# A change to a kernel

A Trainium2 kernel in Tile for eight cores. Each change is traced through the code before it is run; then its result is given, and at the end why.

## The inputs

From the reference program:

~~~python
kernel_name = 'mk_macaron_d2_jaxref_r4_62ea2a'
~~~

The reference program's inputs, by name, type and shape, before any split over the cores:

~~~text
L0_attn_x: bfloat16 [2, 2048, 256]
L0_attn_Wq: bfloat16 [256, 256]
L0_attn_Wk: bfloat16 [256, 256]
L0_attn_Wv: bfloat16 [256, 256]
L0_attn_Wo: bfloat16 [256, 256]
L0_ffn_gate_w: bfloat16 [2, 256]
L0_ffn_w1: bfloat16 [2, 256, 1024]
L0_ffn_b1: bfloat16 [2, 1024]
L0_ffn_w2: bfloat16 [2, 1024, 256]
L0_ffn_b2: bfloat16 [2, 256]
L0_ffn_sw1: bfloat16 [256, 1024]
L0_ffn_sb1: bfloat16 [1024]
L0_ffn_sw2: bfloat16 [1024, 256]
L0_ffn_sb2: bfloat16 [256]
L1_attn_W_qkv: bfloat16 [256, 256]
L1_attn_W_o: bfloat16 [256, 256]
L1_ffn_w_gate: bfloat16 [704, 256]
L1_ffn_w_up: bfloat16 [704, 256]
L1_ffn_w_down: bfloat16 [256, 704]
~~~

## The kernel

This version passes the check below. Parts that the changes do not touch are left out, as marked.

~~~python
import concourse.bass as bass
from concourse import mybir
F32 = mybir.dt.float32
BF = mybir.dt.bfloat16
U16 = mybir.dt.uint16
I32 = mybir.dt.int32
ENGS = (mybir.EngineType.PE, mybir.EngineType.Activation, mybir.EngineType.DVE)
SAFE_NORM2 = 440.0
SHIFT = 40.0
A = mybir.AluOpType
AF = mybir.ActivationFunctionType
AX = mybir.AxisListType
PSUM = bass.MemoryType.PSUM
RG = [list(range(8))]
ALL8 = ("core_a", "core_b", "hbm")
def input_shard_spec():
    return {
        "L0_attn_x": (None, ALL8, None),
        "L1_ffn_w_gate": (ALL8, None),
        "L1_ffn_w_up": (ALL8, None),
        "L1_ffn_w_down": (ALL8, None),
    }
class K:
    def __init__(self, tc, ins, outs):
        self.tc, self.nc, self.ins, self.out = tc, tc.nc, ins, outs[0]
        self.flip = 0
        self.flag = [None, None]
    def evac(self, out, in_):
        self.flip ^= 1
        if self.flip:
            self.nc.vector.tensor_copy(out, in_)
        else:
            self.nc.scalar.copy(out, in_)
    def bcast(self, dst, src, pattern, rearrange=False):
        with self.tc.collective(replica_groups=RG, shared_outs=[dst], sems=1) as cc:
            (recv,) = cc.sems
            kw = {"rearrange": pattern} if rearrange else {"repeat": pattern}
            inc = cc.remote_dma_broadcast_einops(dst, src, remote_sem=recv, **kw)
            cc.wait_inc(recv, inc, acquire=[dst])
    def setup(self):
        nc, ins, cp = self.nc, self.ins, self.cp
        v, g = nc.vector, nc.gpsimd
        self.x = []
        for b in range(2):
            xb = cp.tile([128, 2, 256], BF, name=f"xin{b}")
            nc.sync.dma_start(out=xb[:], in_=ins["L0_attn_x"][b].rearrange("(t p) f -> p t f", p=128))
            self.x.append(xb)
        gw = cp.tile([128, 2, 256], BF, name="gw")
        nc.scalar.dma_start(out=gw[:], in_=ins["L0_ffn_gate_w"][:, :].unsqueeze(0).to_broadcast([128, 2, 256]))
        bl = cp.tile([24, 128], BF, name="bl")
        nc.scalar.dma_start(out=bl[0:8, :], in_=ins["L0_ffn_sb1"][:].rearrange("(c p) -> c p", p=128))
        nc.scalar.dma_start(out=bl[8:24, :], in_=ins["L0_ffn_b1"][:, :].rearrange("e (c p) -> (e c) p", p=128))
        self.w1 = cp.tile([128, 3, 2, 1024], BF, name="w1")
        self.w2 = cp.tile([128, 24, 256], BF, name="w2")
# ... lines 55 to 60 left out
        b2 = cp.tile([128, 3, 256], BF, name="b2")
# ... lines 62 to 64 left out
        for k, n in enumerate(("L0_attn_Wk", "L0_attn_Wv", "L0_attn_Wq", "L0_attn_Wo", "L1_attn_W_qkv", "L1_attn_W_o")):
            if k == 0:
                wt = self.wk.tile([128, 6, 512], BF, name="wt", tag="big", bufs=2)
# ... lines 68 to 70 left out
        wgu = cp.tile([88, 2, 256], BF, name="wgu")
        nc.sync.dma_start(out=wgu[:, 0], in_=ins["L1_ffn_w_gate"][:, :])
        nc.sync.dma_start(out=wgu[:, 1], in_=ins["L1_ffn_w_up"][:, :])
        wdn = cp.tile([32, 704], BF, name="wdn")
        nc.sync.dma_start(out=wdn[:], in_=ins["L1_ffn_w_down"][:, :])
        self.wgu_l, self.wdn_l = wgu, wdn
        idn = cp.tile([128, 128], BF, name="idn")
        g.memset(idn[:], 0.0)
        g.affine_select(idn[:], idn[:], pattern=[[-1, 128]], compare_op=A.not_equal, fill=1.0, base=0, channel_multiplier=1)
        self.idn = idn
        ex = cp.tile([128, 3], F32, name="ex")
        g.memset(ex[:], -0.5)
        g.memset(ex[:, 2:3], -SHIFT)
        self.ex = ex
        gd = cp.tile([128, 256], F32, name="gd")
        v.tensor_tensor(gd[:], gw[:, 1], gw[:, 0], A.subtract)
        self.gd = gd
        pb = self.psum("mB", BF)
        nc.tensor.transpose(pb[:, 0:24], bl[:], idn[0:24, 0:24])
        self.b1 = cp.tile([128, 24], F32, name="b1")
        v.tensor_copy(self.b1[:], pb[:, 0:24])
        hb = cp.tile([128, 256], F32, name="hb")
        g.tensor_tensor(hb[:], b2[:, 0], b2[:, 1], A.add)
        g.tensor_tensor(hb[:], hb[:], b2[:, 2], A.add)
        g.tensor_scalar(hb[:], hb[:], 0.5, None, A.mult)
        self.hb = hb
    def setup2(self):
        nc, cp = self.nc, self.cp
        v, g = nc.vector, nc.gpsimd
        cm = cp.tile([128, 128], BF, name="cm")
# ... lines 101 to 103 left out
        sm = cp.tile([128, 16, 17], BF, name="sm")
# ... lines 105 to 111 left out
        pm = cp.tile([128, 2], F32, name="pm")
        pmt = cp.tile([128, 8], F32, name="pmt")
# ... lines 114 to 119 left out
        tab = cp.tile([128, 8, 8], BF, name="tab")
# ... lines 121 to 124 left out
        w8 = cp.tile([128, 8], F32, name="w8")
        v.tensor_copy(w8[:], tab[:].rearrange("p a b -> p (a b)")[:, bass.ds(pid * 8, 8)])
        wi = cp.tile([128, 8, 128], BF, name="wi")
# ... lines 128 to 131 left out
        self.wkv = cp.tile([128, 2, 512], BF, name="wkv")
        self.wq = cp.tile([128, 2, 256], BF, name="wq")
        self.wo = cp.tile([128, 2, 256], BF, name="wo")
        self.wqkv1 = cp.tile([128, 2, 256], BF, name="wqkv1")
        self.wo1 = cp.tile([128, 2, 256], BF, name="wo1")
        dst = {
            "L0_attn_Wk": self.wkv[:, :, 0:256], "L0_attn_Wv": self.wkv[:, :, 256:512], "L0_attn_Wq": self.wq[:],
            "L0_attn_Wo": self.wo[:], "L1_attn_W_qkv": self.wqkv1[:], "L1_attn_W_o": self.wo1[:],
        }
# ... lines 141 to 148 left out
        wk = self.wk
        gq = wk.tile([88, 512], BF, name="gq", tag="ET", bufs=3)
        yield from self.quant(self.wgu_l[:].rearrange("p a b -> p (a b)"), gq[:], 88, 512)
        dq = wk.tile([32, 704], BF, name="dq", tag="ET", bufs=3)
        yield from self.quant(self.wdn_l[:], dq[:], 32, 704)
        gt = cp.tile([128, 4, 88], BF, name="gt")
# ... lines 155 to 158 left out
        dt = cp.tile([128, 6, 32], BF, name="dt")
        nc.gpsimd.memset(dt[:, 5], 0.0)
        p = self.psum("mB", BF)
        for k in range(6):
            n = 128 if k < 5 else 64
            nc.tensor.transpose(p[0:n, k * 32:k * 32 + 32], dq[:, k * 128:k * 128 + n], self.idn[0:32, 0:32])
        nc.vector.tensor_copy(dt[:, 0:5], p[:, 0:160].rearrange("p (a b) -> p a b", b=32))
        nc.vector.tensor_copy(dt[0:64, 5], p[0:64, 160:192])
        self.gT = cp.tile([128, 8, 4, 88], BF, name="gT")
        self.dT = cp.tile([128, 8, 6, 32], BF, name="dT")
        self.bcast(self.gT[:], gt[:], "R p a b -> S p R a b")
        self.bcast(self.dT[:], dt[:], "R p a b -> S p R a b")
        yield
    def psum(self, tag, dt=F32):
        bufs = {"mA": 3, "mB": 2, "tA": 2, "acc": 1}[tag]
        n = 512 if dt == F32 else 1024
        return self.ps.tile([128, n], dt, name="ps_" + tag, tag=tag, bufs=bufs)
    def quant(self, h, out, np_, n):
        nc, wk = self.nc, self.wk
        v = nc.vector
        nb = n // 16
        C = 1.5 * 2.0 ** 22
        blk = lambda ap: ap.rearrange("p (n k) -> p n k", k=16)
        am = wk.tile([128, nb], F32, name="q_am", bufs=2)[0:np_]
        v.tensor_reduce(am, blk(h), AX.X, A.max, apply_absolute_value=True)
        s = wk.tile([128, nb], F32, name="q_s", bufs=2)[0:np_]
        v.tensor_scalar(s, am, 1.0 / 6.0, 1e-12, A.mult, A.max)
        rs = wk.tile([128, nb], F32, name="q_rs", bufs=2)[0:np_]
        v.reciprocal(rs, s)
        ns = wk.tile([128, nb], F32, name="q_ns", bufs=2)[0:np_]
        v.tensor_scalar(ns, s, -1.0, None, A.mult)
        z = wk.tile([128, n], F32, name="q_z", bufs=2)[0:np_]
        v.tensor_tensor(blk(z), blk(h), rs.unsqueeze(2).to_broadcast([np_, nb, 16]), A.mult)
        y = wk.tile([128, n], BF, name="q_y", bufs=2)[0:np_]
        nc.scalar.mul(y, z, 2.0 ** 22)
        yield
        yi = y.bitcast(U16)
        v.tensor_scalar(yi, yi, 0x7F80, 0x0040, A.bitwise_and, A.bitwise_or)
        u = wk.tile([128, n], F32, name="q_u", bufs=2)[0:np_]
        v.scalar_tensor_tensor(u, y, C, z, A.max, A.add)
        d = wk.tile([128, n], BF, name="q_d", bufs=2)[0:np_]
        v.scalar_tensor_tensor(d, y, C, u, A.max, A.subtract)
        nc.gpsimd.tensor_tensor(blk(out), blk(d), ns.unsqueeze(2).to_broadcast([np_, nb, 16]), A.mult)
        yield
    def ln_stats(self, x):
        nc, wk = self.nc, self.wk
        st = wk.tile([128, 2, 6], F32, name="ln_st", bufs=2)
        mv = wk.tile([128, 2, 2], F32, name="ln_mv", bufs=4)
        ve = wk.tile([128, 2], F32, name="ln_ve", bufs=2)
        rs = wk.tile([128, 2], F32, name="ln_rs", bufs=4)
        for t in range(2):
            nc.vector.bn_stats(st[:, t], x[:, t])
            nc.vector.bn_aggr(mv[:, t], st[:, t])
        nc.vector.tensor_scalar(ve[:], mv[:, :, 1], 1e-5, None, A.add)
        nc.gpsimd.tensor_tensor(rs[:], ve[:], self.ex[:, 0:2], A.pow)
        return mv, rs
    def transpose2(self, dst, src, tag, eng="v"):
        nc = self.nc
        p = self.psum(tag, BF)
        for kc in range(2):
            for t in range(2):
                nc.tensor.transpose(p[:, kc * 256 + t * 128:kc * 256 + t * 128 + 128],
                                    src[:, t, kc * 128:kc * 128 + 128], self.idn[:])
        pv = p[:, 0:512].rearrange("p (a b) -> p a b", a=2)
        if eng == "v":
            nc.vector.tensor_copy(dst, pv)
        else:
            nc.scalar.copy(dst, pv)
    def ffn0(self, b):
        nc, wk = self.nc, self.wk
        v = nc.vector
        x = self.x[b]
        mv, rs = self.ln_stats(x)
        gs = wk.tile([128, 2], F32, name="gs", bufs=2)
        junk = wk.tile([128, 256], F32, name="junk", bufs=1)
        xT = wk.tile([128, 3, 2, 256], BF, name="xT", bufs=2)
        sc = wk.tile([128, 3, 2], F32, name="sc", bufs=2)
        def variant(e, r):
            xn = wk.tile([128, 2, 256], BF, name="xn", bufs=3)
            for t in range(2):
                v.tensor_scalar(xn[:, t], x[:, t], mv[:, t, 0:1], r[:, t:t + 1], A.subtract, A.mult)
            self.transpose2(xT[:, e], xn, "tA", "s" if e == 1 else "v")
        variant(0, rs)
        yield
        for t in range(2):
            v.scalar_tensor_tensor(junk[:], x[:, t], mv[:, t, 0:1], self.gd[:], A.subtract, A.mult, accum_out=gs[:, t:t + 1])
        v.scalar_tensor_tensor(sc[:, 2], gs[:], 0.0, rs[:], A.is_gt, A.mult)
        v.tensor_tensor(sc[:, 1], rs[:], sc[:, 2], A.subtract)
        variant(1, sc[:, 1])
        yield
        variant(2, sc[:, 2])
        yield
        xb = wk.tile([128, 2, 256], F32, name="xb", tag="xo", bufs=6)
        for t in range(2):
            nc.gpsimd.tensor_tensor(xb[:, t], x[:, t], self.hb[:], A.add)
        hT = wk.tile([128, 24, 256], BF, name="hT", tag="big", bufs=2)
        for e in range(3):
            for q in range(4):
                m = self.psum("mA")
                for j in range(2):
                    hc = q * 2 + j
                    for kc in range(2):
                        nc.tensor.matmul(m[:, j * 256:j * 256 + 256], self.w1[:, e, kc, hc * 128:hc * 128 + 128], xT[:, e, kc],
                                         start=kc == 0, stop=kc == 1)
                for j in range(2):
                    c = e * 8 + q * 2 + j
                    if j:
                        v.tensor_scalar(hT[:, c], m[:, 256:512], self.b1[:, c:c + 1], 0.0, A.add, A.max)
                    else:
                        nc.scalar.activation(hT[:, c], m[:, 0:256], AF.Relu, bias=self.b1[:, c:c + 1])
                yield
        xo = wk.tile([128, 2, 256], F32, name="xo", tag="xo", bufs=6)
        for t in range(2):
            a = self.psum("mA" if t else "acc")
            for c in range(24):
                nc.tensor.matmul(a[:, 0:256], hT[:, c, t * 128:t * 128 + 128], self.w2[:, c], start=c == 0, stop=c == 23)
                if c % 8 == 7:
                    yield
            v.scalar_tensor_tensor(xo[:, t], a[:, 0:256], 0.5, xb[:, t], A.mult, A.add)
        self.x[b] = xo
    def attn0(self, b):
        nc, wk = self.nc, self.wk
        v, s = nc.vector, nc.scalar
        x = self.x[b]
        mv, rs = self.ln_stats(x)
        xn = wk.tile([128, 2, 256], BF, name="xn", bufs=3)
        for t in range(2):
            v.tensor_scalar(xn[:, t], x[:, t], mv[:, t, 0:1], rs[:, t:t + 1], A.subtract, A.mult)
        xT = wk.tile([128, 2, 256], BF, name="xTa", bufs=2)
        self.transpose2(xT[:], xn, "mB", "s")
        yield
        ktok = wk.tile([128, 2, 256], BF, name="ktok", bufs=2)
        va = self.va[b]
        for t in range(2):
# ... lines 293 to 295 left out
            mn = wk.tile([128, 256], F32, name="mn1", bufs=2)
# ... lines 297 to 301 left out
        st = self.psum("mB")
        sb = wk.tile([128, 2, 272], BF, name="sb", bufs=2)
# ... lines 304 to 309 left out
        sg = wk.tile([128, 8, 272], BF, name="sg", tag="net", bufs=2)
        self.bcast(sg[:], sb[:, 1], "R p f -> S p R f")
        yield
        kT = wk.tile([128, 2, 256], BF, name="kT", bufs=2)
# ... lines 314 to 319 left out
        mn = wk.tile([128, 512], F32, name="mn", tag="mnx", bufs=2)
# ... lines 321 to 323 left out
        qT = wk.tile([128, 2, 256], BF, name="qT", bufs=2)
        v.scalar_tensor_tensor(qT[:].rearrange("p a b -> p (a b)"), m[:], 0.0, mn[:], A.max, A.add)
        qm = wk.tile([128, 2, 2, 256], BF, name="qm", bufs=2)
# ... lines 327 to 329 left out
        Am = wk.tile([128, 2, 4, 4, 128], BF, name="Am", tag="big", bufs=2)
# ... lines 331 to 347 left out
        pb = wk.tile([128, 272], BF, name="pb", bufs=2)
        s.copy(pb[:], pp[:, 0:272])
        yield
        xo = wk.tile([128, 2, 256], F32, name="xo", tag="xo", bufs=6)
        for t in range(2):
# ... lines 353 to 364 left out
            den = wk.tile([128, 16], F32, name="den", bufs=2)
            v.tensor_scalar(den[:], ov[:, :, 16], 1e-6, None, A.max)
            v.reciprocal(den[:], den[:])
            on = wk.tile([128, 256], BF, name="on", bufs=2)
# ... lines 369 to 372 left out
            yield
        self.x[b] = xo
    def proj_add(self, on, w, xin, xout, tag):
        nc, wk = self.nc, self.wk
        p = self.psum(tag, BF)
        for fc in range(2):
            nc.tensor.transpose(p[:, fc * 128:fc * 128 + 128], on[:, fc * 128:fc * 128 + 128], self.idn[:])
        oT = wk.tile([128, 256], BF, name="oT", bufs=2)
        nc.scalar.copy(oT[:], p[:, 0:256])
        m = self.psum(tag)
        for fc in range(2):
            nc.tensor.matmul(m[:, 0:256], oT[:, fc * 128:fc * 128 + 128], w[:, fc], start=fc == 0, stop=fc == 1)
        nc.vector.tensor_tensor(xout, m[:, 0:256], xin, A.add)
    def ffn1_tile(self, b, t, x, xT, xo, tg, last):
        nc, wk = self.nc, self.wk
        v, s = nc.vector, nc.scalar
        h = wk.tile([128, 704], F32, name="h", bufs=2)
        for ih in range(2):
            ms = [self.psum(tg), self.psum(tg)]
            for gu in range(2):
                for kc in range(2):
                    nc.tensor.matmul(ms[gu][:, 0:352].rearrange("p (r n) -> p r n", r=4), xT[:, kc, t * 128:t * 128 + 128],
                                     self.gT[:, ih * 4:ih * 4 + 4, gu * 2 + kc], start=kc == 0, stop=kc == 1)
            th = wk.tile([128, 352], F32, name="th", bufs=2)
            s.activation(th[:], ms[0][:, 0:352], AF.Tanh, scale=0.5)
            v.scalar_tensor_tensor(th[:], th[:], 1.0, ms[0][:, 0:352], A.add, A.mult)
            v.scalar_tensor_tensor(h[:, ih * 352:ih * 352 + 352], th[:], 0.5, ms[1][:, 0:352], A.mult, A.mult)
            yield
        hq = wk.tile([128, 704], BF, name="hq", bufs=2)
        yield from self.quant(h[:], hq[:], 128, 704)
        p = self.psum(tg, BF)
        for k in range(6):
            n = 128 if k < 5 else 64
            nc.tensor.transpose(p[0:n, k * 128:k * 128 + 128], hq[:, k * 128:k * 128 + n], self.idn[:])
        hqT = wk.tile([128, 6, 128], BF, name="hqT", bufs=2)
        s.copy(hqT[:, 0:5], p[:, 0:640].rearrange("p (a b) -> p a b", b=128))
        v.tensor_copy(hqT[0:64, 5], p[0:64, 640:768])
        yield
        m = self.psum(tg)
        for k in range(6):
            n = 128 if k < 5 else 64
            nc.tensor.matmul(m[:, 0:256].rearrange("p (r n) -> p r n", r=8), hqT[0:n, k], self.dT[0:n, :, k],
                             start=k == 0, stop=k == 5)
        v.scalar_tensor_tensor(xo[:, t], m[:, 0:256], 0.5, x[:, t], A.mult, A.add)
        if last:
            fin = wk.tile([128, 8, 256], BF, name="fin", tag="net", bufs=2)
            self.bcast(fin[:], xo[:, t], "R p f -> S p R f")
            nc.sync.dma_start(out=self.out[b].rearrange("(r t p) f -> p t r f", t=2, p=128)[:, t], in_=fin[:])
        yield
    def ffn1(self, b, last=False, tags=("mB", "mB")):
        nc, wk = self.nc, self.wk
        v, s = nc.vector, nc.scalar
        x = self.x[b]
        mv, rs = self.ln_stats(x)
        xo = wk.tile([128, 2, 256], BF if last else F32, name="xob" if last else "xo", tag="xob" if last else "xo",
                     bufs=2 if last else 6)
        xq = wk.tile([128, 2, 256], BF, name="xq", bufs=2)
        xf = wk.tile([128, 2, 256], F32, name="xf", tag="mnx", bufs=2)
        for t in range(2):
            v.tensor_scalar(xf[:, t], x[:, t], mv[:, t, 0:1], rs[:, t:t + 1], A.subtract, A.mult)
        yield
        yield from self.quant(xf[:].rearrange("p t f -> p (t f)"), xq[:].rearrange("p t f -> p (t f)"), 128, 512)
        xT = wk.tile([128, 2, 256], BF, name="xTa", bufs=2)
        self.transpose2(xT[:], xq, tags[0], "s")
        yield
        g0 = self.ffn1_tile(b, 0, x, xT, xo, tags[0], last)
        g1 = self.ffn1_tile(b, 1, x, xT, xo, tags[1], last)
        for st in range(9):
            if st < 6:
                next(g0)
            if st >= 2 + 0 and st - 2 < 6:
                next(g1)
            yield
        for g_ in (g0, g1):
            for _ in g_:
                pass
        self.x[b] = xo
    def attn1_in(self, b, tg="mB"):
        nc, wk = self.nc, self.wk
        v, s = nc.vector, nc.scalar
        x = self.x[b]
        mv, rs = self.ln_stats(x)
        xn = wk.tile([128, 2, 256], BF, name="xn", bufs=3)
        for t in range(2):
            v.tensor_scalar(xn[:, t], x[:, t], mv[:, t, 0:1], rs[:, t:t + 1], A.subtract, A.mult)
        xT = wk.tile([128, 2, 256], BF, name="xTa", bufs=2)
        self.transpose2(xT[:], xn, tg, "s")
        yield
        m = self.psum(tg)
        qs = wk.tile([128, 2, 256], BF, name="qs", bufs=2)
        for t in range(2):
            for kc in range(2):
                nc.tensor.matmul(m[:, t * 256:t * 256 + 256], xT[:, kc, t * 128:t * 128 + 128], self.wqkv1[:, kc],
                                 start=kc == 0, stop=kc == 1)
        s.copy(qs[:].rearrange("p a b -> p (a b)"), m[:])
        qr = wk.tile([128, 16, 32], BF, name="qr", bufs=2)
        self.bcast(qr[:].rearrange("p (r t) f -> p r t f", t=2), qs[:], "R p t (S f) -> S p R t f", rearrange=True)
        yield
        xp = self.xp[b]
        v.tensor_copy(xp[:].rearrange("p i (h d) -> p i h d", h=2)[:, :, :, 0:16], qr[:].rearrange("p i (h d) -> p i h d", h=2))
        for c in range(2):
            p = self.psum(tg, BF)
            for i in range(8):
                nc.tensor.transpose(p[0:64, i * 128:i * 128 + 128], xp[:, c * 8 + i], self.idn[:])
            v.tensor_copy(self.XT[b][0][0:16, c * 1024:c * 1024 + 1024], p[0:16, :])
            s.copy(self.XT[b][1][32:48, c * 1024:c * 1024 + 1024], p[32:48, :])
        self.guard(b, tg)
        yield
    def guard(self, b, tg):
        nc, wk = self.nc, self.wk
        v = nc.vector
        xh = self.xp[b][:].rearrange("p i (h d) -> p i h d", h=2)[:, :, :, 0:16]
        sq = wk.tile([128, 512], F32, name="sq", tag="mnx", bufs=2)
        sv = sq[:].rearrange("p (i h d) -> p i h d", i=16, h=2)
        v.tensor_tensor(sv, xh, xh, A.mult)
        n2 = wk.tile([128, 32], F32, name="n2", tag="junk", bufs=1)
        v.tensor_reduce(n2[:], sq[:].rearrange("p (a d) -> p a d", d=16), AX.X, A.add)
        mx = wk.tile([128, 1], BF, name="mx", tag="n1", bufs=2)
        v.tensor_reduce(mx[:], n2[:], AX.X, A.max)
        p = self.psum(tg, BF)
        nc.tensor.transpose(p[0:1, 0:128], mx[:], self.idn[:])
        m1 = wk.tile([1, 1], F32, name="m1", tag="n1", bufs=2)
        v.tensor_reduce(m1[:], p[0:1, 0:128], AX.X, A.max)
        fl = self.cp.tile([1, 1], I32, name=f"fl{b}")
        v.tensor_scalar(fl[:], m1[:], SAFE_NORM2, None, A.is_gt)
        self.flag[b] = nc.values_load(fl[0:1, 0:1], engines=ENGS, min_val=0, max_val=1)
    def attn1_safe(self, b, ao):
        nc, wk = self.nc, self.wk
        v, s = nc.vector, nc.scalar
        xp = self.xp[b]
        for h in range(2):
            XT = self.XT[b][h]
            for i in range(16):
                mx = wk.tile([128, 4], F32, name="smx", tag="den", bufs=2)
                q = XT[:, i * 128:i * 128 + 128]
                for c in range(4):
                    m = self.psum("mA")
                    nc.tensor.matmul(m[:], q, XT[:, c * 512:c * 512 + 512], start=True, stop=True)
                    v.tensor_reduce(mx[:, c:c + 1], m[:], AX.X, A.max)
                nm = wk.tile([128, 1], F32, name="snm", tag="n1", bufs=2)
                v.tensor_reduce(nm[:], mx[:], AX.X, A.max)
                v.tensor_scalar(nm[:], nm[:], -0.25, None, A.mult)
                a = self.psum("acc")
                for c in range(4):
                    m = self.psum("mA")
                    nc.tensor.matmul(m[:], q, XT[:, c * 512:c * 512 + 512], start=True, stop=True)
                    E = wk.tile([128, 512], BF, name="Eu", bufs=4)
                    s.activation(E[:], m[:], AF.Exp, scale=0.25, bias=nm[:])
                    p = self.psum("tA", BF)
                    for k in range(4):
                        nc.tensor.transpose(p[:, k * 128:k * 128 + 128], E[:, k * 128:k * 128 + 128], self.idn[:])
                    T = wk.tile([128, 512], BF, name="ETu", bufs=3)
                    v.tensor_copy(T[:], p[:, 0:512])
                    for k in range(4):
                        j = c * 4 + k
                        nc.tensor.matmul(a[:, 0:17], T[:, k * 128:k * 128 + 128], xp[:, j, h * 32:h * 32 + 17],
                                         start=j == 0, stop=j == 15)
                den = wk.tile([128, 1], F32, name="sden", tag="n1", bufs=2)
                v.reciprocal(den[:], a[:, 16:17])
                v.tensor_scalar(ao[:, i, h * 16:h * 16 + 16], a[:, 0:16], den[:], None, A.mult)
    def attn1(self, b):
        nc, wk = self.nc, self.wk
        v, s = nc.vector, nc.scalar
        xp = self.xp[b]
        blocks = [(i, j) for i in range(16) for j in range(i, 16)]
        groups = [blocks[k:k + 4] for k in range(0, 136, 4)]
        G = len(groups)
        units = [(h, k) for h in range(2) for k in range(G)]
        ao = wk.tile([128, 16, 32], BF, name="ao", bufs=2)
        V = lambda i, h: xp[:, i, h * 32:h * 32 + 17]
        acc = {}
        def pv(lhsT, h, src, dst):
            first = h not in acc
            if first:
                acc[h] = self.psum("acc")
            nc.tensor.matmul(acc[h][:, dst * 17:dst * 17 + 17], lhsT, V(src, h), start=first, stop=True,
                             skip_group_check=True)
        def scores(h, gr):
            XT = self.XT[b][h]
            m = self.psum("mA")
            k = 0
            while k < 4:
                i, j = gr[k]
                n = 1
                while k + n < 4 and gr[k + n][0] == i:
                    n += 1
                nc.tensor.matmul(m[:, k * 128:(k + n) * 128], XT[:, i * 128:i * 128 + 128],
                                 XT[:, j * 128:(j + n) * 128], start=True, stop=True, skip_group_check=True)
                k += n
            E = wk.tile([128, 512], BF, name="Eu", bufs=4)
            s.activation(E[:], m[:], AF.Exp, scale=0.25, bias=self.ex[:, 2:3])
            return E
        def part1(h, gr, E):
            p = self.psum("tA", BF)
            off = []
            for k, (i, j) in enumerate(gr):
                e = E[:, k * 128:k * 128 + 128]
                if i != j:
                    n = len(off)
                    nc.tensor.transpose(p[:, n * 128:n * 128 + 128], e, self.idn[:])
                    off.append((i, j))
                pv(e, h, i, j)
            T = wk.tile([128, 512], BF, name="ETu", bufs=3)
            if off:
                v.tensor_copy(T[:, 0:len(off) * 128], p[:, 0:len(off) * 128])
            return T, off
        def part2(h, T, off):
            for n, (i, j) in enumerate(off):
                pv(T[:, n * 128:n * 128 + 128], h, j, i)
        def finish(h):
            ov = acc[h][:, 0:272].rearrange("p (i d) -> p i d", d=17)
            den = wk.tile([128, 16], F32, name="den", bufs=2)
            v.reciprocal(den[:], ov[:, :, 16])
            v.tensor_tensor(ao[:, :, h * 16:h * 16 + 16], ov[:, :, 0:16], den[:].unsqueeze(2).to_broadcast([128, 16, 16]), A.mult)
        Es, Ts = {}, {}
        N = len(units)
        for k in range(N + 3):
            if k < N:
                Es[k] = scores(units[k][0], groups[units[k][1]])
            if 0 <= k - 2 < N:
                h, g_ = units[k - 2]
                Ts[k - 2] = part1(h, groups[g_], Es.pop(k - 2))
            if 0 <= k - 3 < N:
                h, g_ = units[k - 3]
                part2(h, *Ts.pop(k - 3))
                if g_ == G - 1:
                    finish(h)
            yield
        with self.tc.If(self.flag[b] > 0, preferred_fallthrough_block=False):
            self.attn1_safe(b, ao)
        ar = wk.tile([128, 2, 256], BF, name="ar", bufs=2)
        self.bcast(ar[:], ao[:], "R p (S t) f -> S p t (R f)", rearrange=True)
        self.ar = ar
        yield
    def attn1_out(self, b, tg="mB"):
        wk = self.wk
        ar = self.ar
        xo = wk.tile([128, 2, 256], F32, name="xo", tag="xo", bufs=6)
        for t in range(2):
            self.proj_add(ar[:, t], self.wo1, self.x[b][:, t], xo[:, t], tg)
            yield
        self.x[b] = xo
    def run(self):
        nc, tc = self.nc, self.tc
        with tc.tile_pool(name="cp", bufs=1) as cp, tc.tile_pool(name="wk", bufs=2) as wk, \
                tc.tile_pool(name="ps", bufs=1, space=PSUM) as ps:
            self.cp, self.wk, self.ps = cp, wk, ps
            self.setup()
            self.va = [cp.tile([128, 2, 16, 17], BF, name=f"va{b}") for b in range(2)]
            self.xp = [cp.tile([128, 16, 64], BF, name=f"xp{b}") for b in range(2)]
            self.XT = [[cp.tile([128, 2048], BF, name=f"XT{b}{h}") for h in range(2)] for b in range(2)]
            def chain(*gens):
                for g_ in gens:
                    yield from g_()
            def merge(*pairs):
                st = [[g_, n, 0] for g_, n in pairs]
                while st:
                    e = min(st, key=lambda q: (q[2] + 0.5) / q[1])
                    try:
                        next(e[0])
                        e[2] += 1
                    except StopIteration:
                        st.remove(e)
            def misc():
                for b in range(2):
                    nc.gpsimd.memset(self.va[b][:, :, :, 16:17], 1.0)
                yield
                for b in range(2):
                    nc.gpsimd.memset(self.xp[b][:], 0.0)
                    nc.gpsimd.memset(self.xp[b][:].rearrange("p i (h d) -> p i h d", h=2)[:, :, :, 16:17], 1.0)
                    for h in range(2):
                        nc.gpsimd.memset(self.XT[b][h][:], 0.0)
                    yield
            f0 = self.ffn0(0)
            for _ in range(3):
                next(f0)
            f1 = self.ffn0(1)
            merge((f0, 18), (chain(self.setup2, misc), 10))
            merge((f1, 21), (self.attn0(0), 15))
            merge((self.ffn0(0), 21), (self.attn0(1), 15))
            merge((self.ffn0(1), 21), (chain(lambda: self.ffn1(0), lambda: self.attn1_in(0)), 16))
            merge((self.attn1(0), 72), (chain(lambda: self.ffn1(1), lambda: self.attn1_in(1)), 16))
            merge((self.attn1(1), 72), (chain(lambda: self.attn1_out(0), lambda: self.ffn1(0, last=True)), 24))
            merge((chain(lambda: self.attn1_out(1), lambda: self.ffn1(1, last=True, tags=("mA", "mB"))), 20))
def kernel(tc, ins, outs):
    K(tc, ins, outs).run()
~~~

## The check

Each version is built for the chip and then run in the instruction-level simulator with its race detector on. The run must end, and the outputs must be finite and agree with the reference within bounds. A version can fail by a data race, a semaphore race, a deadlock, NaN or inf, wrong values, a read of memory that it has not written, or a refusal by the build. The simulator fills memory that was never written with NaN and refuses most reads of bytes that still belong to an earlier tile. Tile gives a tile its slot at its first write; tiles of one tag take their slots in the order in which the code first writes them, while other ready work may be reordered; a deadlock over slots is found when the kernel is built.

## Change 1, to the kernel above

~~~diff
--- before.py
+++ after.py
@@ -25,6 +25,8 @@
         self.tc, self.nc, self.ins, self.out = tc, tc.nc, ins, outs[0]
         self.flip = 0
         self.flag = [None, None]
+        self.ao = [None, None]
+        self.ar = {}
     def evac(self, out, in_):
         self.flip ^= 1
         if self.flip:
@@ -78,9 +80,10 @@
         g.memset(idn[:], 0.0)
         g.affine_select(idn[:], idn[:], pattern=[[-1, 128]], compare_op=A.not_equal, fill=1.0, base=0, channel_multiplier=1)
         self.idn = idn
-        ex = cp.tile([128, 3], F32, name="ex")
+        ex = cp.tile([128, 4], F32, name="ex")
         g.memset(ex[:], -0.5)
-        g.memset(ex[:, 2:3], -SHIFT)
+        g.memset(ex[:, 2:3], 0.5)
+        g.memset(ex[:, 3:4], -SHIFT)
         self.ex = ex
         gd = cp.tile([128, 256], F32, name="gd")
         v.tensor_tensor(gd[:], gw[:, 1], gw[:, 0], A.subtract)
@@ -170,35 +173,36 @@
         self.bcast(self.dT[:], dt[:], "R p a b -> S p R a b")
         yield
     def psum(self, tag, dt=F32):
-        bufs = {"mA": 3, "mB": 2, "tA": 2, "acc": 1}[tag]
+        bufs = 2
         n = 512 if dt == F32 else 1024
         return self.ps.tile([128, n], dt, name="ps_" + tag, tag=tag, bufs=bufs)
-    def quant(self, h, out, np_, n):
+    def quant(self, h, out, np_, n, sd=None, rs=None):
         nc, wk = self.nc, self.wk
         v = nc.vector
         nb = n // 16
-        C = 1.5 * 2.0 ** 22
         blk = lambda ap: ap.rearrange("p (n k) -> p n k", k=16)
+        rep = lambda ap: ap.unsqueeze(2).to_broadcast([np_, nb, 16])
         am = wk.tile([128, nb], F32, name="q_am", bufs=2)[0:np_]
         v.tensor_reduce(am, blk(h), AX.X, A.max, apply_absolute_value=True)
         s = wk.tile([128, nb], F32, name="q_s", bufs=2)[0:np_]
-        v.tensor_scalar(s, am, 1.0 / 6.0, 1e-12, A.mult, A.max)
-        rs = wk.tile([128, nb], F32, name="q_rs", bufs=2)[0:np_]
-        v.reciprocal(rs, s)
-        ns = wk.tile([128, nb], F32, name="q_ns", bufs=2)[0:np_]
-        v.tensor_scalar(ns, s, -1.0, None, A.mult)
+        if sd is None:
+            v.tensor_scalar(s, am, 1.0 / 6.0, 1e-12, A.mult, A.max)
+        else:
+            v.tensor_scalar(s, am, 1.0 / 6.0, sd, A.mult, A.max)
+        r = wk.tile([128, nb], F32, name="q_rs", bufs=2)[0:np_]
+        v.reciprocal(r, s)
+        if sd is not None:
+            v.tensor_scalar(s, s, rs, None, A.mult)
         z = wk.tile([128, n], F32, name="q_z", bufs=2)[0:np_]
-        v.tensor_tensor(blk(z), blk(h), rs.unsqueeze(2).to_broadcast([np_, nb, 16]), A.mult)
-        y = wk.tile([128, n], BF, name="q_y", bufs=2)[0:np_]
-        nc.scalar.mul(y, z, 2.0 ** 22)
-        yield
-        yi = y.bitcast(U16)
-        v.tensor_scalar(yi, yi, 0x7F80, 0x0040, A.bitwise_and, A.bitwise_or)
-        u = wk.tile([128, n], F32, name="q_u", bufs=2)[0:np_]
-        v.scalar_tensor_tensor(u, y, C, z, A.max, A.add)
-        d = wk.tile([128, n], BF, name="q_d", bufs=2)[0:np_]
-        v.scalar_tensor_tensor(d, y, C, u, A.max, A.subtract)
-        nc.gpsimd.tensor_tensor(blk(out), blk(d), ns.unsqueeze(2).to_broadcast([np_, nb, 16]), A.mult)
+        v.scalar_tensor_tensor(blk(z), blk(h), 64.0, rep(r), A.mult, A.mult)
+        m = wk.tile([128, n], BF, name="q_m", bufs=2)[0:np_]
+        v.tensor_scalar(m.bitcast(U16), z.bitcast(U16)[:, 1::2], 0x7F80, 0x0040, A.bitwise_and, A.bitwise_or)
+        v.tensor_scalar(m, m, 96.0, None, A.max)
+        yield
+        u = wk.tile([128, n], BF, name="q_u", bufs=2)[0:np_]
+        v.scalar_tensor_tensor(u, z, 1.0 / 64.0, m, A.mult, A.add)
+        v.tensor_tensor(u, u, m, A.subtract)
+        nc.gpsimd.tensor_tensor(blk(out), blk(u), rep(s), A.mult)
         yield
     def ln_stats(self, x):
         nc, wk = self.nc, self.wk
@@ -269,7 +273,7 @@
                 yield
         xo = wk.tile([128, 2, 256], F32, name="xo", tag="xo", bufs=6)
         for t in range(2):
-            a = self.psum("mA" if t else "acc")
+            a = self.psum("acc")
             for c in range(24):
                 nc.tensor.matmul(a[:, 0:256], hT[:, c, t * 128:t * 128 + 128], self.w2[:, c], start=c == 0, stop=c == 23)
                 if c % 8 == 7:
@@ -383,20 +387,46 @@
         for fc in range(2):
             nc.tensor.matmul(m[:, 0:256], oT[:, fc * 128:fc * 128 + 128], w[:, fc], start=fc == 0, stop=fc == 1)
         nc.vector.tensor_tensor(xout, m[:, 0:256], xin, A.add)
-    def ffn1_tile(self, b, t, x, xT, xo, tg, last):
+    def ffn1_tile(self, b, t, xo, tg, silu, last):
         nc, wk = self.nc, self.wk
         v, s = nc.vector, nc.scalar
+        x = self.x[b][:, t]
+        st = wk.tile([128, 6], F32, name="f_st", bufs=2)
+        mv = wk.tile([128, 2], F32, name="f_mv", bufs=2)
+        ve = wk.tile([128, 2], F32, name="f_ve", bufs=2)
+        rs = wk.tile([128, 2], F32, name="f_rs", bufs=4)
+        v.bn_stats(st[:], x)
+        v.bn_aggr(mv[:], st[:])
+        v.tensor_scalar(ve[:], mv[:, 1:2].to_broadcast([128, 2]), 1e-5, None, A.add)
+        nc.gpsimd.tensor_tensor(rs[:], ve[:], self.ex[:, 1:3], A.pow)
+        xc = wk.tile([128, 256], F32, name="xc", bufs=2)
+        v.tensor_scalar(xc[:], x, mv[:, 0:1], None, A.subtract)
+        sd = wk.tile([128, 1], F32, name="f_sd", bufs=2)
+        v.tensor_scalar(sd[:], rs[:, 1:2], 1e-12, None, A.mult)
+        xq = wk.tile([128, 256], BF, name="xq", bufs=2)
+        yield
+        yield from self.quant(xc[:], xq[:], 128, 256, sd[:], rs[:, 0:1])
+        p = self.psum(tg, BF)
+        for kc in range(2):
+            nc.tensor.transpose(p[:, kc * 128:kc * 128 + 128], xq[:, kc * 128:kc * 128 + 128], self.idn[:])
+        xT = wk.tile([128, 2, 128], BF, name="xTf", bufs=2)
+        s.copy(xT[:], p[:, 0:256].rearrange("p (a b) -> p a b", a=2))
+        yield
         h = wk.tile([128, 704], F32, name="h", bufs=2)
         for ih in range(2):
             ms = [self.psum(tg), self.psum(tg)]
             for gu in range(2):
                 for kc in range(2):
-                    nc.tensor.matmul(ms[gu][:, 0:352].rearrange("p (r n) -> p r n", r=4), xT[:, kc, t * 128:t * 128 + 128],
+                    nc.tensor.matmul(ms[gu][:, 0:352].rearrange("p (r n) -> p r n", r=4), xT[:, kc],
                                      self.gT[:, ih * 4:ih * 4 + 4, gu * 2 + kc], start=kc == 0, stop=kc == 1)
             th = wk.tile([128, 352], F32, name="th", bufs=2)
-            s.activation(th[:], ms[0][:, 0:352], AF.Tanh, scale=0.5)
-            v.scalar_tensor_tensor(th[:], th[:], 1.0, ms[0][:, 0:352], A.add, A.mult)
-            v.scalar_tensor_tensor(h[:, ih * 352:ih * 352 + 352], th[:], 0.5, ms[1][:, 0:352], A.mult, A.mult)
+            if silu:
+                s.activation(th[:], ms[0][:, 0:352], AF.Silu)
+                v.tensor_tensor(h[:, ih * 352:ih * 352 + 352], th[:], ms[1][:, 0:352], A.mult)
+            else:
+                s.activation(th[:], ms[0][:, 0:352], AF.Tanh, scale=0.5)
+                v.scalar_tensor_tensor(th[:], th[:], 1.0, ms[0][:, 0:352], A.add, A.mult)
+                v.scalar_tensor_tensor(h[:, ih * 352:ih * 352 + 352], th[:], 0.5, ms[1][:, 0:352], A.mult, A.mult)
             yield
         hq = wk.tile([128, 704], BF, name="hq", bufs=2)
         yield from self.quant(h[:], hq[:], 128, 704)
@@ -413,37 +443,23 @@
             n = 128 if k < 5 else 64
             nc.tensor.matmul(m[:, 0:256].rearrange("p (r n) -> p r n", r=8), hqT[0:n, k], self.dT[0:n, :, k],
                              start=k == 0, stop=k == 5)
-        v.scalar_tensor_tensor(xo[:, t], m[:, 0:256], 0.5, x[:, t], A.mult, A.add)
+        v.scalar_tensor_tensor(xo, m[:, 0:256], 0.5, x, A.mult, A.add)
         if last:
             fin = wk.tile([128, 8, 256], BF, name="fin", tag="net", bufs=2)
-            self.bcast(fin[:], xo[:, t], "R p f -> S p R f")
+            self.bcast(fin[:], xo, "R p f -> S p R f")
             nc.sync.dma_start(out=self.out[b].rearrange("(r t p) f -> p t r f", t=2, p=128)[:, t], in_=fin[:])
         yield
-    def ffn1(self, b, last=False, tags=("mB", "mB")):
-        nc, wk = self.nc, self.wk
-        v, s = nc.vector, nc.scalar
-        x = self.x[b]
-        mv, rs = self.ln_stats(x)
+    def ffn1(self, b, last=False, tags=("mB", "mB"), silu=False, lag=3):
+        wk = self.wk
         xo = wk.tile([128, 2, 256], BF if last else F32, name="xob" if last else "xo", tag="xob" if last else "xo",
                      bufs=2 if last else 6)
-        xq = wk.tile([128, 2, 256], BF, name="xq", bufs=2)
-        xf = wk.tile([128, 2, 256], F32, name="xf", tag="mnx", bufs=2)
-        for t in range(2):
-            v.tensor_scalar(xf[:, t], x[:, t], mv[:, t, 0:1], rs[:, t:t + 1], A.subtract, A.mult)
-        yield
-        yield from self.quant(xf[:].rearrange("p t f -> p (t f)"), xq[:].rearrange("p t f -> p (t f)"), 128, 512)
-        xT = wk.tile([128, 2, 256], BF, name="xTa", bufs=2)
-        self.transpose2(xT[:], xq, tags[0], "s")
-        yield
-        g0 = self.ffn1_tile(b, 0, x, xT, xo, tags[0], last)
-        g1 = self.ffn1_tile(b, 1, x, xT, xo, tags[1], last)
-        for st in range(9):
-            if st < 6:
-                next(g0)
-            if st >= 2 + 0 and st - 2 < 6:
-                next(g1)
-            yield
-        for g_ in (g0, g1):
+        gs = [self.ffn1_tile(b, t, xo[:, t], tags[t], silu, last) for t in range(2)]
+        for k in range(10 + lag):
+            for t in range(2):
+                if 0 <= k - t * lag < 10:
+                    next(gs[t])
+            yield
+        for g_ in gs:
             for _ in g_:
                 pass
         self.x[b] = xo
@@ -496,13 +512,14 @@
         fl = self.cp.tile([1, 1], I32, name=f"fl{b}")
         v.tensor_scalar(fl[:], m1[:], SAFE_NORM2, None, A.is_gt)
         self.flag[b] = nc.values_load(fl[0:1, 0:1], engines=ENGS, min_val=0, max_val=1)
-    def attn1_safe(self, b, ao):
+    def attn1_safe(self, b, t, ao):
         nc, wk = self.nc, self.wk
         v, s = nc.vector, nc.scalar
         xp = self.xp[b]
         for h in range(2):
             XT = self.XT[b][h]
-            for i in range(16):
+            for r in range(8):
+                i = 2 * r + t
                 mx = wk.tile([128, 4], F32, name="smx", tag="den", bufs=2)
                 q = XT[:, i * 128:i * 128 + 128]
                 for c in range(4):
@@ -529,38 +546,48 @@
                                          start=j == 0, stop=j == 15)
                 den = wk.tile([128, 1], F32, name="sden", tag="n1", bufs=2)
                 v.reciprocal(den[:], a[:, 16:17])
-                v.tensor_scalar(ao[:, i, h * 16:h * 16 + 16], a[:, 0:16], den[:], None, A.mult)
+                v.tensor_scalar(ao[:, t, r, h * 16:h * 16 + 16], a[:, 0:16], den[:], None, A.mult)
     def attn1(self, b):
         nc, wk = self.nc, self.wk
         v, s = nc.vector, nc.scalar
         xp = self.xp[b]
-        blocks = [(i, j) for i in range(16) for j in range(i, 16)]
-        groups = [blocks[k:k + 4] for k in range(0, 136, 4)]
-        G = len(groups)
-        units = [(h, k) for h in range(2) for k in range(G)]
-        ao = wk.tile([128, 16, 32], BF, name="ao", bufs=2)
+        P = [2 * r for r in range(8)]
+        Q = [2 * r + 1 for r in range(8)]
+        rows = [(i, P[a:] + Q) for a, i in enumerate(P)]
+        early = [(i, j) for i, js in rows for j in js]
+        late = [(Q[a], j) for a in range(8) for j in Q[a:]]
+        units = []
+        for part in (early, late):
+            for h in range(2):
+                units += [(h, part[k:k + 4]) for k in range(0, len(part), 4)]
+        NE = 2 * (len(early) // 4)
+        N = len(units)
+        ao = wk.tile([128, 2, 8, 32], BF, name="ao", bufs=2)
+        self.ao[b] = ao
         V = lambda i, h: xp[:, i, h * 32:h * 32 + 17]
-        acc = {}
+        XTt = lambda h: self.XT[b][h][:].rearrange("p (r t c) -> p t r c", t=2, c=128)
+        acc = [None, None]
         def pv(lhsT, h, src, dst):
-            first = h not in acc
+            t, r = dst % 2, dst // 2
+            first = acc[t] is None
             if first:
-                acc[h] = self.psum("acc")
-            nc.tensor.matmul(acc[h][:, dst * 17:dst * 17 + 17], lhsT, V(src, h), start=first, stop=True,
+                acc[t] = self.psum("acc")
+            nc.tensor.matmul(acc[t][:, (h * 8 + r) * 17:(h * 8 + r) * 17 + 17], lhsT, V(src, h), start=first, stop=True,
                              skip_group_check=True)
         def scores(h, gr):
             XT = self.XT[b][h]
             m = self.psum("mA")
             k = 0
-            while k < 4:
+            while k < len(gr):
                 i, j = gr[k]
                 n = 1
-                while k + n < 4 and gr[k + n][0] == i:
+                while k + n < len(gr) and gr[k + n] == (i, j + 2 * n):
                     n += 1
                 nc.tensor.matmul(m[:, k * 128:(k + n) * 128], XT[:, i * 128:i * 128 + 128],
-                                 XT[:, j * 128:(j + n) * 128], start=True, stop=True, skip_group_check=True)
+                                 XTt(h)[:, j % 2, j // 2:j // 2 + n], start=True, stop=True, skip_group_check=True)
                 k += n
             E = wk.tile([128, 512], BF, name="Eu", bufs=4)
-            s.activation(E[:], m[:], AF.Exp, scale=0.25, bias=self.ex[:, 2:3])
+            s.activation(E[:], m[:], AF.Exp, scale=0.25, bias=self.ex[:, 3:4])
             return E
         def part1(h, gr, E):
             p = self.psum("tA", BF)
@@ -579,39 +606,61 @@
         def part2(h, T, off):
             for n, (i, j) in enumerate(off):
                 pv(T[:, n * 128:n * 128 + 128], h, j, i)
-        def finish(h):
-            ov = acc[h][:, 0:272].rearrange("p (i d) -> p i d", d=17)
-            den = wk.tile([128, 16], F32, name="den", bufs=2)
-            v.reciprocal(den[:], ov[:, :, 16])
-            v.tensor_tensor(ao[:, :, h * 16:h * 16 + 16], ov[:, :, 0:16], den[:].unsqueeze(2).to_broadcast([128, 16, 16]), A.mult)
+        def finish(t):
+            ov = acc[t][:, 0:272].rearrange("p (h r d) -> p h r d", h=2, d=17)
+            den = wk.tile([128, 2, 8], F32, name="den", bufs=2)
+            v.reciprocal(den[:], ov[:, :, :, 16])
+            for h in range(2):
+                v.tensor_tensor(ao[:, t, :, h * 16:h * 16 + 16], ov[:, h, :, 0:16],
+                                den[:, h].unsqueeze(2).to_broadcast([128, 8, 16]), A.mult)
         Es, Ts = {}, {}
-        N = len(units)
         for k in range(N + 3):
             if k < N:
-                Es[k] = scores(units[k][0], groups[units[k][1]])
+                Es[k] = scores(*units[k])
             if 0 <= k - 2 < N:
-                h, g_ = units[k - 2]
-                Ts[k - 2] = part1(h, groups[g_], Es.pop(k - 2))
+                Ts[k - 2] = part1(*units[k - 2], Es.pop(k - 2))
             if 0 <= k - 3 < N:
-                h, g_ = units[k - 3]
-                part2(h, *Ts.pop(k - 3))
-                if g_ == G - 1:
-                    finish(h)
-            yield
+                part2(units[k - 3][0], *Ts.pop(k - 3))
+                if k - 3 == NE - 1:
+                    finish(0)
+                if k - 3 == N - 1:
+                    finish(1)
+            yield
+    def attn1_send(self, b, ts):
+        ao = self.ao[b]
         with self.tc.If(self.flag[b] > 0, preferred_fallthrough_block=False):
-            self.attn1_safe(b, ao)
-        ar = wk.tile([128, 2, 256], BF, name="ar", bufs=2)
-        self.bcast(ar[:], ao[:], "R p (S t) f -> S p t (R f)", rearrange=True)
-        self.ar = ar
-        yield
-    def attn1_out(self, b, tg="mB"):
+            for t in ts:
+                self.attn1_safe(b, t, ao)
+        for t in ts:
+            ar = self.wk.tile([128, 256], BF, name="ar", bufs=2)
+            self.bcast(ar[:].rearrange("p (r f) -> p r f", r=8), ao[:, t], "R p S f -> S p R f", rearrange=True)
+            self.ar[b, t] = ar
+    def attn1_out(self, b, t, xo, tg="mB"):
+        self.proj_add(self.ar[b, t][:], self.wo1, self.x[b][:, t], xo[:, t], tg)
+    def tail(self, b, tags=("mB", "mB"), silu=False):
         wk = self.wk
-        ar = self.ar
         xo = wk.tile([128, 2, 256], F32, name="xo", tag="xo", bufs=6)
-        for t in range(2):
-            self.proj_add(ar[:, t], self.wo1, self.x[b][:, t], xo[:, t], tg)
-            yield
-        self.x[b] = xo
+        xb = wk.tile([128, 2, 256], BF, name="xob", bufs=2)
+        if b == 0:
+            self.attn1_send(b, (0, 1))
+            yield
+        for t in range(2):
+            if b == 1:
+                self.attn1_send(b, (t,))
+                yield
+            self.attn1_out(b, t, xo, tags[t])
+            yield
+            if t == 1:
+                self.x[b] = xo
+        gs = [self.ffn1_tile(b, t, xb[:, t], tags[t], silu, True) for t in range(2)]
+        for k in range(13):
+            for t in range(2):
+                if 0 <= k - t * 3 < 10:
+                    next(gs[t])
+            yield
+        for g_ in gs:
+            for _ in g_:
+                pass
     def run(self):
         nc, tc = self.nc, self.tc
         with tc.tile_pool(name="cp", bufs=1) as cp, tc.tile_pool(name="wk", bufs=2) as wk, \
@@ -650,9 +699,10 @@
             merge((f0, 18), (chain(self.setup2, misc), 10))
             merge((f1, 21), (self.attn0(0), 15))
             merge((self.ffn0(0), 21), (self.attn0(1), 15))
-            merge((self.ffn0(1), 21), (chain(lambda: self.ffn1(0), lambda: self.attn1_in(0)), 16))
-            merge((self.attn1(0), 72), (chain(lambda: self.ffn1(1), lambda: self.attn1_in(1)), 16))
-            merge((self.attn1(1), 72), (chain(lambda: self.attn1_out(0), lambda: self.ffn1(0, last=True)), 24))
-            merge((chain(lambda: self.attn1_out(1), lambda: self.ffn1(1, last=True, tags=("mA", "mB"))), 20))
+            merge((self.ffn0(1), 21), (chain(lambda: self.ffn1(0, tags=("mB", "tA"), silu=True), lambda: self.attn1_in(0)), 16))
+            merge((self.attn1(0), 72), (chain(lambda: self.ffn1(1), lambda: self.attn1_in(1)), 13))
+            merge((self.attn1(1), 72), (self.tail(0), 18))
+            for _ in self.tail(1, silu=True):
+                pass
 def kernel(tc, ins, outs):
     K(tc, ins, outs).run()
~~~

### Trace

1. Hunks in order.
 - `__init__`: adds `self.ao`, `self.ar`.
 - `setup`: `ex` widens to 4 columns (-0.5, -0.5, 0.5, -SHIFT).
 - `psum`: every tag gets 2 banks.
 - `quant`: new arithmetic, tag `q_m`, `q_u` in bf16, optional `sd`, `rs`; `q_y`, `q_d`, `q_ns` go.
 - `ffn0`: both accumulators use `acc`.
 - `ffn1_tile`: own statistics, quantization and transpose per tile; tags `f_*`, `xc`, `xq`, `xTf`; optional Silu.
 - `ffn1`: driver with lag 3.
 - `attn1_safe`: takes `t`, writes `ao[:, t, r]`.
 - `attn1`: even/odd block order, two `acc` tiles indexed by t, strided `XTt`.
 - `attn1_send`, `attn1_out`, `tail`: If, broadcast and output per t.
 - `run`: new merges.

2. `ex`. `g.memset(ex[:], -0.5)` covers all columns, then column 2 gets 0.5 and column 3 gets -40. `ln_stats` reads 0:2, both -0.5. `ffn1_tile` reads `self.ex[:, 1:3]`, that is -0.5 and 0.5, so `rs[:, 0]` is 1/std and `rs[:, 1]` is std. The Exp bias moved to `3:4`. Every printed reader agrees.

3. PSUM space and holders. Four tags times 2 is 8 banks, the whole of PSUM per the Trainium skill; before it was 3+2+2+1 = 8. Does `mA` starve with 2? In `ffn0` and `scores` each `m` is consumed in the step that writes it. The `ffn0` accumulator that was held in `mA` across yields has moved to `acc`, so the other users of `mA` still have two banks. The two `ffn0` accumulators follow one another in `acc`. No shortage appears.

4. `quant` arithmetic. With v = h/s, |v| ≤ 6, `z` is 64v. `z.bitcast(U16)[:, 1::2]` picks the high half of each fp32, n elements of 2n, matching m's n. The mask with 0x7F80 and OR 0x0040 gives 1.5·2^(e+6), e the exponent of v. `96.0` is the value for e = 0.
 bf16 has 7 stored mantissa bits, so near 1.5·2^(e+6) the spacing is 2^(e-1): 0.5 for v<2, 1 for 2 to 4, 2 for 4 to 6. Those are the old steps: the old fp32 constant 1.5·2^22 has spacing 0.5.
 Test v = 2.6: z = 166.4, m = 192, sum 194.6, bf16 spacing 1, u = 195, minus 192 gives 3. Test v = -0.3: m = 96, 95.7 rounds to 95.5, result -0.5. The old path gives the same magnitudes, negated and then corrected by `ns`; the new one keeps the sign and multiplies by `s`.
 A zero block gives z = 0, m = max(subnormal, 96) = 96, result 0. Finite and equal.

5. The `sd` form. `xc` is x-mean without 1/std. s = max(am/6, 1e-12·std), r = 1/s, then `v.tensor_scalar(s, s, rs, None, A.mult)` restores the scale after `reciprocal` has read s. The ratio xc/s equals the normalized ratio, so only rounding ties can differ. In-place writes on the Vector engine are ordered by Tile. `sd[:]` and `rs[:, 0:1]` are fp32 `[128, 1]` operands, a legal scalar form.

6. Generator counts. `ffn1_tile` yields 1 + 2 + 1 + 2 + 2 + 1 + 1 = 10. The driver takes ten `next` calls per tile for k = 0..9 and 3..12. Tile 1 reads `self.x[b]` at k = 3, still the old x, because `self.x[b] = xo` comes after the loop. In `tail`, `self.x[b] = xo` is set at t == 1 before any tile generator's first `next`, so both tiles read the attention output.
 Holders across yields such as `h`, `hq`, `hqT`, `xTf`, `q_z`, `q_m`, `q_s` have at most one instance per tile generator, two in all against 2 slots. PSUM pairs `ms` are drained before the yield.

7. Attention coverage. Early list: sum over a of (8-a)+8 = 36+64 = 100, 25 groups per head; late list 36, 9 groups per head. N = 68, NE = 50, every group has 4 blocks, so all 512 columns of `m` are written before Exp.
 Pair (0,1): `pv(e, h, 0, 1)` feeds odd destination 1, part2 feeds even destination 0. Pair (3,3) is late and feeds 3 once. Even destinations get even sources and all odd sources in the early list; odd destinations get even sources early and odd ones late. At k = 52, `part1` of unit 50 touches odd `acc[1]` only, part2 of unit 49 is issued, then `finish(0)` reads `acc[0]`: complete. At k = 70 `finish(1)` follows unit 67.

8. Accumulation bits. One `start=True` per bank: unit 0 at block (0,0) for `acc[0]`, unit 2 at block (0,1) for `acc[1]`. The Trainium skill's PSUM page says `first_mm` clears the whole bank's bits and later matmuls overwrite where clear, add where set. Columns (h*8+r)*17 end at 272 and are disjoint, so first contributions overwrite and later ones add. `finish(0)` reads another bank than the one being written.

9. Run merging in `scores`. From (0,14) the next is (0,1); 14+2 ≠ 1, so no false run. Middle trip: group (0,8),(0,10),(0,12),(0,14) gives n = 4 and `XTt(h)[:, 0, 4:8]`, 4×128 columns at stride 256, the right blocks. The last run (15,15) reads r = 7. The output is a 2-D `m[:, k*128:...]` and the moving operand is 3-D, with equal element counts of 512. Whether the builder compares dimensions is not shown; the flat element order agrees, so the values are right.

10. Safe branch inside the merge. The keys are 0.5/72 and 1.5/72 = 0.021 for `attn1(1)`, then 0.5/18 = 0.028 for `tail(0)` before 2.5/72 = 0.035. So the If is traced after units 0 and 1 have produced E, before any `pv`. No `acc` tile of batch 1 is live, and the two `m` tiles have been read. Two `Eu` tiles of four are live across the If. Does the branch run out? Each E there dies before the one after next is needed, and Tile takes slots from a free pool, so the other two suffice. Both `acc` slots are free for `a`.

11. Sends. `ao[:, t]` is `[128, 8, 32]` with r as S; `"R p S f -> S p R f"` puts peer R's 32 columns at R*32, as the old `(R f)` did with i = 2S+t. `ar` has 2 slots; `tail(0)` holds two and both are read by `proj_add` before `tail(1)` writes. For b = 1 the second If writes `ao[:, 1]` while the first send reads `ao[:, 0]`: disjoint. The broadcast stays outside the If, so all cores issue it. Both flags are loaded by `guard` earlier.

12. `finish` shapes: `ov[:, :, :, 16]` is `[128, 2, 8]` as `den`; per head `[128, 8, 16]` on all operands. SBUF shrinks: `q_y`, `q_d` and `xf` go, `q_u` halves, against small additions. Silu is a listed function.

13. Weighing. No fault is certain. The riskiest new access is the second-head and odd accumulation in the shared `acc` banks, closed by `first = acc[t] is None` with disjoint 17-column slots. The remaining doubt is at the build: the 3-D moving operand beside a 2-D output, and the `Eu` slots across the If. The forecast is a pass.

Verdict before the run: it passes the check (chance of passing: 77 in 100).

### Result

The version deadlocked.

~~~text
concourse.bass_interp.DeadlockException: Deadlock detected!
Tile Eu_3240 (needed by I-3220, BassTileConditionalBlock from kernel.py::631) is waiting for a slot of tag 'Eu' (without tag= or offset=, a tile's tag is its name) of pool 'wk' (bufs=4); only 2 of that tag's slots are held (by Eu_3212, Eu_3216), but this control-flow block can't start until as many are free as its body uses.
If the tiles on a line above must be live at the same time, raise bufs= for their tag or give some of them another tag.
Core 0, ins I-5784, InstRemoteDMABroadcastHostgenTriggerAnt from kernel.py::40 deadlocked waiting for instruction I-4100, InstTensorScalarPtr from kernel.py::549 to complete in instruction I-5784
Core 0, ins I-5784, InstRemoteDMABroadcastHostgenTriggerAnt from kernel.py::40 deadlocked waiting for instruction I-3540, InstTensorScalarPtr from kernel.py::549 to complete in instruction I-5784
Core 0, ins I-5784, InstRemoteDMABroadcastHostgenTriggerAnt from kernel.py::40 dea
~~~

## Trying a fix

The message says that the conditional block I-3220, from line 631, waits for `Eu_3240`; `Eu` has 4 slots and only `Eu_3212` and `Eu_3216` hold any, but the block cannot start until as many are free as its body uses. `attn1_safe` writes far more than four `Eu` tiles, so it wants all 4. Step 10 of the trace saw the two live tiles and wrongly let the other two suffice. In `merge((self.attn1(1), 72), (self.tail(0), 18))` two `scores` calls come first, then the If; `part1`, which reads both tiles, follows it and takes `tA` and `acc` tiles behind the block's own, so neither side moves. The broadcasts at line 40 wait behind the block; the message is cut there. A repair can trace the If with no `Eu` tile live. Taking the first step of `tail(0)` before that merge does so and needs no space; the Ifs of `tail(1)` already follow all units.

~~~diff
--- before.py
+++ after.py
@@ -702,5 +702,7 @@
             merge((self.ffn0(1), 21), (chain(lambda: self.ffn1(0, tags=("mB", "tA"), silu=True), lambda: self.attn1_in(0)), 16))
             merge((self.attn1(0), 72), (chain(lambda: self.ffn1(1), lambda: self.attn1_in(1)), 13))
-            merge((self.attn1(1), 72), (self.tail(0), 18))
+            t0 = self.tail(0)
+            next(t0)
+            merge((self.attn1(1), 72), (t0, 18))
             for _ in self.tail(1, silu=True):
                 pass
~~~

Before the merge every generator has ended, so the E tiles, both `acc` tiles and the `tA`, `mA`, `den` and `n1` tiles of batch 0 have had their last reads, and the block can take every slot. Its first yield follows the sends, so outputs and later units still interleave. No tile is added. Remaining risk is a second fault hidden so far: the strided moving operand, the Silu values, or a race around the per-tile sends. These look sound, so a pass is likely. Chance of passing: 82 in 100.

The patched version passed the check.

The pass confirms that the block can start once it is traced before `attn1(1)`; the patched version was not run on a chip. The patch cures the fault. It gives up the `scores` of units 0 and 1 of `attn1(1)` coming before the If in the code; the sends still come before the rest of that merge. The run did not single out any other hunk. The message also names another tag as a remedy: an `Eu` tag of its own in `attn1_safe`, at the cost of SBUF space.

## Why change 1 failed

The deciding rule is in the message: a control-flow block starts only when a tag has as many free slots as the body uses, so the two free slots of `Eu` were too few for this body, and the two held ones belonged to tiles that are read only after the block. Before the change the If stood in `attn1(b)` after the whole loop, where every E had been consumed, and no other generator in that merge used `Eu`.

On a chip. The build stops while the instructions are being ordered, so no program exists and nothing reaches a chip.

The trace in hindsight. Step 10 stood at the fault. It traced the merge correctly, then closed with "Tile takes slots from a free pool, so the other two suffice". That holds for tiles written one by one, but an If is scheduled as one unit, so its slots cannot be handed out and returned among outside work.

The printed code also showed the second half of the cycle: the readers of the two E tiles are written after the If, behind its body's tiles of `tA` and `acc`. Finding `acc` and `mA` free was true but beside the point; the question was who releases `Eu`, and where that is written.

Step 13 repeats the doubt about "the `Eu` slots across the If" and still forecasts a pass. The merge keys of step 10, which decide where the If is traced, hold, as do the counts of steps 6 and 7 (ten yields, 100 and 36 blocks, N = 68, NE = 50), and the 3-D moving operand that step 9 left open is in the patched version too. Step 12 counts `xf` as space freed, but `mn` and `sq` still hold its tag `mnx` at the same size.

To carry over. When an If is moved into a generator that is merged with another, list the tiles live at the point where it is emitted and compare their tags with those of the tiles that the body first writes; a block needs the slots of those tiles, at most the tag's `bufs`, free at its start, and a live tile whose readers must wait behind the block, as here through `tA` and `acc`, cannot free one.
